# A change to a kernel

A Trainium2 kernel in Tile. Each change is traced through the code before it is run; then its result is given, and at the end why.

## The inputs

From the reference program:

~~~python
kernel_name = 'mk_decoder_preln_d2_seqx_r4_3fa9d4'
~~~

The reference program's inputs, by name, type and shape:

~~~text
x: float32 [32, 100, 256]
ctx_512: float32 [32, 361, 128]
L0_attn_Wq: float32 [16, 256, 64]
L0_attn_Wk: float32 [16, 256, 64]
L0_attn_Wv: float32 [16, 256, 64]
L0_attn_Wo: float32 [16, 64, 256]
L0_attn_bq: float32 [16, 64]
L0_attn_bk: float32 [16, 64]
L0_attn_bv: float32 [16, 64]
L0_attn_bo: float32 [256]
L0_xattn_Wq: float32 [256, 256]
L0_xattn_Wkv: float32 [512, 128]
L0_xattn_Wo: float32 [256, 256]
L0_ffn_gate_w: float32 [256, 8]
L0_ffn_Wg: float32 [8, 256, 704]
L0_ffn_Wu: float32 [8, 256, 704]
L0_ffn_Wd: float32 [8, 704, 256]
L0_ffn_Sg: float32 [256, 352]
L0_ffn_Su: float32 [256, 352]
L0_ffn_Sd: float32 [352, 256]
L1_attn_W1: float32 [256, 768]
L1_attn_b1: float32 [768]
L1_attn_W2: float32 [256, 256]
L1_attn_b2: float32 [256]
L1_xattn_Wq: float32 [256, 1024]
L1_xattn_Wk: float32 [128, 1024]
L1_xattn_Wv: float32 [128, 1024]
L1_xattn_Wo: float32 [1024, 256]
L1_xattn_bo: float32 [256]
L1_ffn_gate_weight: float32 [64, 256]
L1_ffn_e_bias: float32 [64]
L1_ffn_w1: float32 [64, 128, 256]
L1_ffn_w2: float32 [64, 256, 128]
L1_ffn_w3: float32 [64, 128, 256]
L1_ffn_shared_gate: float32 [256, 256]
L1_ffn_shared_up: float32 [256, 256]
L1_ffn_shared_down: float32 [256, 256]
~~~

## The kernel

This version passes the check below. Parts that the changes do not touch are left out, as marked.

~~~python
from contextlib import ExitStack
import concourse.bass as bass
import concourse.tile as tile
from concourse import mybir
from concourse._compat import with_exitstack
from concourse.masks import make_identity
F32 = mybir.dt.float32
I32 = mybir.dt.int32
U32 = mybir.dt.uint32
AF = mybir.ActivationFunctionType
ALU = mybir.AluOpType
AX = mybir.AxisListType
P = 128
NB = 32
T = 100
NT = NB * T
D = 256
NK = D // P
H = 16
L = 361
KC = 121
NKC = 3
LP = KC * NKC
CD = 128
E0, I0, IS0 = 8, 704, 352
E1, F1, FS1 = 64, 128, 256
TOPK, NG, TG, CAP = 8, 8, 4, 256
SCALE1 = 2.5
EPS = 1e-5
LOW = -3.0e38
class Kernel:
    def __init__(self, ctx, tc, a):
        self.ctx, self.tc, self.nc, self.a = ctx, tc, tc.nc, a
        nc = tc.nc
# ... lines 35 to 43 stand in the diff
            nc.sync.dma_start(self.x[:, 4 * g : 4 * g + 4, :], xd[:, 4 * g : 4 * g + 4, :])
# ... lines 45 to 60 stand in the diff
            self.nc.scalar.copy(out, in_)
        else:
            self.nc.vector.tensor_copy(out, in_)
    def mm(self, out, pairs):
        n = len(pairs)
        for i, (l, r) in enumerate(pairs):
            self.nc.tensor.matmul(out, lhsT=l, rhs=r, start=(i == 0), stop=(i == n - 1))
    def row_bias(self, pool, src, n, tag):
        t = pool.tile([P, n], F32, tag=tag, name=tag)
        self.nc.sync.dma_start(t, src.partition_broadcast(P))
        return t
    def mid(self, ap, n):
        p, f = ap.shape
        return ap.unsqueeze(1).to_broadcast([p, n, f])
    def last(self, ap, n):
        shape = list(ap.shape) + [n]
        return ap.unsqueeze(len(shape) - 1).to_broadcast(shape)
    def tri(self, pool, name, pattern, mult, on, off, base=0):
        t = pool.tile([T, T], F32, tag=name, name=name)
        self.nc.gpsimd.memset(t, on)
        self.nc.gpsimd.affine_select(
            out=t, in_=t, compare_op=ALU.is_ge, fill=off, base=base,
            pattern=[[pattern, T]], channel_multiplier=mult,
        )
        return t
    def layernorm(self, ph, bias=None, keep=None):
        nc, x = self.nc, self.x
        with self.tc.tile_pool(name=f"ln{ph}", bufs=1) as lp:
            st = lp.tile([T, NB, 6], F32, tag="st", name="st")
# ... lines 90 to 92 left out
            for g in range(0, NB, G):
                gs = slice(g, g + G)
                for b in range(g, g + G):
                    nc.vector.bn_stats(st[:, b, :], x[:, b, :])
                    nc.vector.bn_aggr(mv[:, b, :], st[:, b, :])
                nc.vector.tensor_scalar_add(rstd[:, gs], mv[:, gs, 1], EPS)
                nc.scalar.activation(rstd[:, gs], rstd[:, gs], AF.Sqrt)
                nc.vector.reciprocal(rstd[:, gs], rstd[:, gs])
                for b in range(g, g + G, 2):
                    xn = lp.tile([T, 2, D], F32, tag="xn", name="xn", bufs=3)
                    for j in range(2):
                        nc.vector.tensor_scalar(
                            xn[:, j, :], x[:, b + j, :], mv[:, b + j, 0:1], rstd[:, b + j : b + j + 1],
                            ALU.subtract, ALU.mult,
                        )
                        if bias is not None:
                            nc.gpsimd.tensor_tensor(
                                x[:, b + j, :], x[:, b + j, :], bias[:T, :], ALU.add
# ... lines 111 to 115 left out
                    pt = self.bank_t()[:, : NK * 2 * T].rearrange("p (k c) -> p k c", k=NK)
                    for k in range(NK):
                        for j in range(2):
                            nc.tensor.transpose(
                                pt[:, k, j * T : (j + 1) * T],
                                xn[:, j, k * P : (k + 1) * P], self.ident[:T, :T],
                            )
                    self.evac(self.xnT[:, :, b * T : (b + 2) * T], pt)
    def xn_of(self, k, b, n=1):
        return self.xnT[:, k, b * T : (b + n) * T]
    def scaled(self, pool, zT, pz, rz):
        nc = self.nc
        n = rz.shape[2]
        pt = self.bank_t()[:, : 4 * T].rearrange("p (c t) -> p c t", c=4)
        by_row = pool.tile([T, 4, n, P // n], F32, tag="by_row", name="by_row", bufs=2)
        nc.gpsimd.tensor_copy(by_row, self.last(rz, P // n))
        for c in range(4):
            nc.tensor.transpose(
                pt[:, c, :], by_row[:, c].rearrange("p h d -> p (h d)"), self.ident[:T, :T]
            )
        rT = pool.tile([P, 4, T], F32, tag="rT", name="rT", bufs=2)
        nc.scalar.copy(rT, pt)
        nc.vector.tensor_tensor(zT, pz, rT, ALU.mult)
    def out_proj(self, b, zT, wo):
        nc = self.nc
        po = self.bank_m()[:T, :D]
        self.mm(po, [(zT[:, c, :], wo[:, c, :]) for c in range(zT.shape[1])])
        nc.vector.tensor_tensor(self.x[:, b, :], po, self.x[:, b, :], ALU.add)
# ... lines 144 to 149 stand in the diff
            wq, wk, wv = (v.rearrange("p (k n) -> p k n", k=NK) for v in (wq, wk, wv))
            wo = wo.rearrange("p (c n) -> p c n", c=8)
            for t, n in ((wq, "wq0"), (wk, "wk0"), (wv, "wv0"), (wo, "wo0")):
                nc.sync.dma_start(t, a[n].rearrange("(k p) n -> p k n", p=P))
            cp = st.enter_context(tc.tile_pool(name="c0a", bufs=1))
            pool = st.enter_context(tc.tile_pool(name="p0a", bufs=2))
            bqk = cp.tile([P, 2, 8], F32, tag="bqk", name="bqk")
            nc.sync.dma_start(bqk[:, 0, :], a["bq0"])
            nc.sync.dma_start(bqk[:, 1, :], a["bk0"])
            bv = self.row_bias(cp, a["bv0"], 1024, "bv")
            bo = self.row_bias(cp, a["bo0"], D, "bo")
            keep = self.tri(cp, "keep", -1, 1, 1.0, 0.0)
            neg = self.tri(cp, "neg", -1, 1, 0.0, -100000.0)
            self.layernorm("0a", bias=bo)
            for b0 in range(0, NB, 2):
                qkT = []
                for s, ws in enumerate((wq, wk)):
                    t = pool.tile([P, 8, 2 * T], F32, tag=f"qk{s}", name=f"qk{s}")
                    for c in range(0, 8, 2):
                        pm = self.bank_m()[:, : 4 * T].rearrange("p (c t) -> p c t", c=2)
                        for j in range(2):
                            self.mm(pm[:, j, :], [
                                (ws[:, k, (c + j) * P : (c + j + 1) * P], self.xn_of(k, b0, 2))
                                for k in range(NK)
                            ])
                        for j in range(2):
                            if j:
                                nc.scalar.activation(
                                    t[:, c + j, :], pm[:, j, :], AF.Identity, bias=bqk[:, s, c + j : c + j + 1]
                                )
                            else:
                                nc.vector.tensor_scalar_add(
                                    t[:, c + j, :], pm[:, j, :], bqk[:, s, c + j : c + j + 1]
                                )
                    qkT.append(t)
                for b in (b0, b0 + 1):
                    self.l0_attn_batch(pool, b, (b - b0) * T, *qkT, wv, bv, wo, keep, neg)
    def l0_attn_batch(self, pool, b, at, qT, kT, wv, bv, wo, keep, neg):
        nc = self.nc
        cols = slice(at, at + T)
        v = pool.tile([T, 1024], F32, tag="v", name="v")
        for n in range(2):
            pm = self.bank_m()[:T, :]
            self.mm(pm, [(self.xn_of(k, b), wv[:, k, n * 512 : (n + 1) * 512]) for k in range(NK)])
            nc.vector.tensor_tensor(
                v[:, n * 512 : (n + 1) * 512], pm, bv[:T, n * 512 : (n + 1) * 512], ALU.add
            )
        zT = pool.tile([P, 8, T], F32, tag="zT", name="zT")
        for g in range(2):
            s = pool.tile([T, 2, 4, T], F32, tag="s", name="s", bufs=3)
            for j in range(2):
                r = slice(64 * j, 64 * j + 64)
                pq = self.bank_s()[:T, : 4 * T].rearrange("p (c t) -> p c t", c=4)
                for c in range(4):
                    self.mm(pq[:, c, :], [(qT[r, 4 * g + c, cols], kT[r, 4 * g + c, cols])])
                nc.vector.scalar_tensor_tensor(
                    s[:, j], pq, 0.125, self.mid(keep, 4), ALU.mult, ALU.mult
                )
            s8 = s.rearrange("p j c t -> p (j c) t")
            nc.gpsimd.tensor_tensor(s8, s8, self.mid(neg, 8), ALU.add)
            m = pool.tile([T, 8], F32, tag="m", name="m", bufs=3)
            nc.vector.tensor_reduce(m, s8, AX.X, ALU.max, negate=True)
            nc.gpsimd.tensor_tensor(s8, s8, self.last(m, T), ALU.add)
            nc.scalar.activation(s8, s8, AF.Exp)
            rz = pool.tile([T, 8], F32, tag="rz", name="rz", bufs=3)
            nc.vector.tensor_reduce(rz, s8, AX.X, ALU.add)
            nc.vector.reciprocal(rz, rz)
            pz = self.bank_z()[:, : 4 * T].rearrange("p (c t) -> p c t", c=4)
            for j in range(2):
                pt = self.bank_t()[:T, : 4 * T].rearrange("p (c t) -> p c t", c=4)
                for c in range(4):
                    nc.tensor.transpose(pt[:, c, :], s[:, j, c, :], self.ident[:T, :T])
                sT = pool.tile([T, 4, T], F32, tag="sT", name="sT", bufs=3)
                self.evac(sT, pt, 1 if j else 2)
                for c in range(4):
                    h = 2 * c + j
                    self.mm(
                        pz[64 * j : 64 * j + 64, c, :],
                        [(v[:, g * 512 + h * 64 : g * 512 + (h + 1) * 64], sT[:, c, :])],
# ... lines 229 to 332 stand in the diff
            wo = w[:, 4096:6144].rearrange("p (c n) -> p c n", c=8)
            nc.sync.dma_start(wq, a["xq1"].rearrange("(k p) n -> p k n", p=P))
            nc.sync.dma_start(wk, a["xk1"])
# ... lines 336 to 382 stand in the diff
            wv = w[:, 2048:2560].rearrange("p (k n) -> p k n", k=NK)
            wo = w[:, 2560:3584].rearrange("p (c n) -> p c n", c=4)
            for t, n in ((wk, "wk1"), (wq, "wq1"), (wv, "wv1"), (wo, "wo1")):
                nc.sync.dma_start(t, a[n].rearrange("(k p) n -> p k n", p=P))
            cp = st.enter_context(tc.tile_pool(name="c1a", bufs=1))
            pool = st.enter_context(tc.tile_pool(name="p1a", bufs=2))
            bqk = cp.tile([P, 2, 4], F32, tag="bqk", name="bqk")
            nc.sync.dma_start(bqk[:, 0, :], a["bq1"])
            nc.sync.dma_start(bqk[:, 1, :], a["bk1"])
            bv = self.row_bias(cp, a["bv1"], D, "bv")
            bo = self.row_bias(cp, a["bo1"], D, "bo")
            keep = self.tri(cp, "keepT", 1, -1, 1.0, 0.0)
            vs = self.padded_values(cp, 3, T, 1)
            self.layernorm("1a", bias=bo)
            for b0 in range(0, NB, 4):
                qkT = []
                for s, ws in enumerate((wq, wk)):
                    t = pool.tile([P, 4, 4 * T], F32, tag=f"qk{s}", name=f"qk{s}")
                    for c in range(4):
                        pm = self.bank_m()[:, : 4 * T]
                        self.mm(pm, [(ws[:, k, c * P : (c + 1) * P], self.xn_of(k, b0, 4)) for k in range(NK)])
                        nc.scalar.activation(t[:, c, :], pm, AF.Identity, bias=bqk[:, s, c : c + 1])
                    qkT.append(t)
                qT, kT = qkT
                for b in range(b0, b0 + 4):
                    at = slice((b - b0) * T, (b - b0 + 1) * T)
                    v = vs[b % 3][:, 0, :]
                    pm = self.bank_m()[:T, :D]
                    self.mm(pm, [(self.xn_of(k, b), wv[:, k, :]) for k in range(NK)])
                    nc.vector.tensor_tensor(
                        self.unpadded(v), *(t.rearrange("p (h d) -> p h d", h=H) for t in (pm, bv[:T, :])), ALU.add
                    )
                    pz = self.bank_z()[:, : 4 * T].rearrange("p (c t) -> p c t", c=4)
                    for j in range(4):
                        r = slice(32 * j, 32 * j + 32)
                        pq = self.bank_s()[:T, : 4 * T].rearrange("p (c t) -> p c t", c=4)
                        for c in range(4):
                            self.mm(pq[:, c, :], [(kT[r, c, at], qT[r, c, at])])
                        s = pool.tile([T, 4, T], F32, tag="s", name="s", bufs=4)
                        nc.vector.tensor_tensor(s, pq, self.mid(keep, 4), ALU.mult)
                        for c in range(4):
                            h = 4 * c + j
                            self.mm(pz[r, c, :], [(v[:, h * 32 : (h + 1) * 32], s[:, c, :])])
                    zT = pool.tile([P, 4, T], F32, tag="zT", name="zT")
                    nc.scalar.copy(zT, pz)
                    self.out_proj(b, zT, wo)
    def glu(self, pool, b0, wg, wu, wd, chunks, add):
        nc = self.nc
        n = len(chunks)
        hT = pool.tile([P, n, 4 * T], F32, tag="hT", name="hT")
        for i, (c0, c) in enumerate(chunks):
            pg, pu = self.bank_s()[:c, : 4 * T], self.bank_t()[:c, : 4 * T]
            for p, ws in ((pg, wg), (pu, wu)):
                self.mm(p, [(ws[:, k, c0 : c0 + c], self.xn_of(k, b0, 4)) for k in range(NK)])
            g = pool.tile([P, 4 * T], F32, tag="g", name="g", bufs=3)
            nc.scalar.activation(g[:c, :], pg, AF.Silu)
            nc.vector.tensor_tensor(hT[:c, i, :], pu, g[:c, :], ALU.mult)
        for b in range(b0, b0 + 4):
            pd = self.bank_m()[:T, :D]
            at = slice((b - b0) * T, (b - b0 + 1) * T)
            self.mm(pd, [(hT[:c, i, at], wd[:c, i, :]) for i, (_, c) in enumerate(chunks)])
            add(b, pd)
    def l0_ffn(self):
        nc, tc, a = self.nc, self.tc, self.a
        x = self.x
        chunks = [(c, min(P, I0 - c)) for c in range(0, I0, P)]
# ... lines 449 to 454 stand in the diff
            gw = cp.tile([P, NK, E0], F32, tag="gw", name="gw")
            nc.sync.dma_start(gw, a["gate0"].rearrange("(k p) n -> p k n", p=P))
            def load(g, u, d, width):
                wg = wp.tile([P, NK, I0], F32, tag="wg", name="wg")[:, :, :width]
                wu = wp.tile([P, NK, I0], F32, tag="wu", name="wu")[:, :, :width]
                wd = wp.tile([P, n, D], F32, tag="wd", name="wd")
                nc.sync.dma_start(wg, g.rearrange("(k p) i -> p k i", p=P))
                nc.sync.dma_start(wu, u.rearrange("(k p) i -> p k i", p=P))
                full = width // P
                nc.sync.dma_start(
                    wd[:, :full, :], d[: full * P, :].rearrange("(c p) n -> p c n", p=P)
                )
                nc.sync.dma_start(wd[: width - full * P, full, :], d[full * P :, :])
                return wg, wu, wd
            shared = load(a["sg0"], a["su0"], a["sd0"], IS0)
            self.layernorm("0f")
            pr = self.bank_z()[:T, : NB * E0].rearrange("p (b e) -> p b e", b=NB)
            for b in range(NB):
                self.mm(pr[:, b, :], [(self.xn_of(k, b), gw[:, k, :]) for k in range(NK)])
            lg = cp.tile([T, NB, E0], F32, tag="lg", name="lg")
            nc.vector.tensor_copy(lg, pr)
            top = cp.tile([T, NB, 8], F32, tag="top", name="top")
            ti = cp.tile([T, NB, 8], U32, tag="ti", name="ti")
# ... lines 478 to 480 left out
            tf = cp.tile([T, NB, 2], F32, tag="tf", name="tf")
            nc.vector.tensor_copy(tf, ti[:, :, 0:2])
            pr2 = cp.tile([T, 2, NB], F32, tag="pr2", name="pr2")
            nc.vector.tensor_tensor(pr2[:, 1, :], top[:, :, 1], top[:, :, 0], ALU.subtract)
            nc.scalar.activation(pr2[:, 1, :], pr2[:, 1, :], AF.Exp)
            nc.vector.tensor_scalar_add(pr2[:, 0, :], pr2[:, 1, :], 1.0)
            nc.vector.reciprocal(pr2[:, 0, :], pr2[:, 0, :])
            nc.vector.tensor_tensor(pr2[:, 1, :], pr2[:, 1, :], pr2[:, 0, :], ALU.mult)
            io = cp.tile([T, E0], F32, tag="io", name="io")
            nc.gpsimd.iota(io, pattern=[[1, E0]], base=0, channel_multiplier=0,
                           allow_small_or_imprecise_dtypes=True)
            comb = cp.tile([T, NB, E0], F32, tag="comb", name="comb")
            hot = cp.tile([T, NB, E0], F32, tag="hot", name="hot")
            for i, t in enumerate((comb, hot)):
                nc.vector.tensor_tensor(t, self.mid(io, NB), self.last(tf[:, :, i], E0), ALU.is_equal)
                nc.vector.tensor_tensor(t, t, self.last(pr2[:, i, :], E0), ALU.mult)
            nc.vector.tensor_tensor(comb, comb, hot, ALU.add)
            def plain(b, pd):
                nc.vector.tensor_tensor(x[:, b, :], pd, x[:, b, :], ALU.add)
            for b0 in range(0, NB, 4):
                self.glu(pool, b0, *shared, schunks, plain)
            for e in range(E0):
                w = load(a["wg0"][e], a["wu0"][e], a["wd0"][e], I0)
                def weighted(b, pd):
                    nc.vector.scalar_tensor_tensor(
                        x[:, b, :], pd, comb[:, b, e : e + 1], x[:, b, :], ALU.mult, ALU.add
                    )
                for b0 in range(0, NB, 4):
                    self.glu(pool, b0, *w, chunks, weighted)
    def l1_ffn(self):
# ... lines 511 to 516 stand in the diff
            w = self.wts.tile([P, 3584], F32, tag="wB", name="wB2")
            wg, wu, wd, gw = (
                w[:, o : o + m].rearrange("p (k n) -> p k n", k=NK)
                for o, m in ((0, 512), (512, 512), (1024, 512), (1536, 128))
            )
            for t, n in ((gw, "gate1"), (wg, "sg1"), (wu, "su1"), (wd, "sd1")):
                nc.sync.dma_start(t, a[n].rearrange("(k p) n -> p k n", p=P))
            cp = st.enter_context(tc.tile_pool(name="c1f", bufs=1))
            eb = self.row_bias(cp, a["e_bias1"], E1, "eb")
            self.layernorm("1f", keep=xn_d)
            slots = cp.tile([T, NB, TOPK], F32, tag="slots", name="slots")
            slot = cp.tile([T, NB, TOPK], I32, tag="slot", name="slot")
            wk = cp.tile([T, NB, TOPK], F32, tag="wk", name="wk")
            ids = cp.tile([P, 2, E1], I32, tag="ids", name="ids")
            def plain(b, pd):
                nc.vector.tensor_tensor(x[:, b, :], pd, x[:, b, :], ALU.add)
            with ExitStack() as rt:
                pool = rt.enter_context(tc.tile_pool(name="s1f", bufs=2))
                rp = rt.enter_context(tc.tile_pool(name="r1f", bufs=1))
                sc = self.scores(rp, gw)
                for b0 in range(0, NB, 4):
                    self.glu(pool, b0, wg, wu, wd, [(0, P), (P, P)], plain)
                self.route(rt, rp, sc, eb, slots, slot, wk, ids)
            pool = st.enter_context(tc.tile_pool(name="p1f", bufs=2))
            for e in range(E1):
# ... lines 542 to 545 left out
                xe = pool.tile([P, NK, CAP], F32, tag="xe", name="xe", bufs=3)
                pt = self.bank_t().rearrange("p (k s) -> p k s", k=NK)
                for s in range(2):
                    xg = pool.tile([P, D], F32, tag="xg", name="xg", bufs=8)
                    nc.gpsimd.indirect_dma_start(
                        out=xg, out_offset=None, in_=xn_d[:, :],
                        in_offset=bass.IndirectOffsetOnAxis(ap=ids[:, s, e : e + 1], axis=0),
                        bounds_check=NT - 1, oob_is_err=True,
                    )
                    for k in range(NK):
                        nc.tensor.transpose(
                            pt[:, k, s * P : (s + 1) * P], xg[:, k * P : (k + 1) * P], self.ident
                        )
                self.evac(xe, pt)
                ph = self.bank_s()
                for i in range(2):
                    self.mm(
                        ph[:, i * CAP : (i + 1) * CAP],
                        [(we[:, (2 * i + k) * P : (2 * i + k + 1) * P], xe[:, k, :]) for k in range(NK)],
# ... lines 565 to 568 left out
                nc.vector.tensor_tensor(hT, ph[:, CAP:], g, ALU.mult)
                py = self.bank_m()
                for s in range(2):
                    self.mm(py[:, s * D : (s + 1) * D], [(hT[:, s * P : (s + 1) * P], we[:, 512:])])
                y = pool.tile([P, 2, D], F32, tag="ye", name="ye", bufs=3)
                self.evac(y, py.rearrange("p (s d) -> p s d", s=2))
# ... lines 575 to 578 left out
            for b in range(NB):
                for k in range(TOPK):
                    y = pool.tile([T, D], F32, tag="yk", name="yk", bufs=16)
                    nc.gpsimd.indirect_dma_start(
                        out=y, out_offset=None, in_=ye_d[:, :],
                        in_offset=bass.IndirectOffsetOnAxis(ap=slot[:, b, k : k + 1], axis=0),
                        bounds_check=E1 * CAP - 1, oob_is_err=True,
                    )
                    nc.vector.scalar_tensor_tensor(
                        x[:, b, :], y, wk[:, b, k : k + 1], x[:, b, :], ALU.mult, ALU.add
# ... lines 589 to 591 left out
    def scores(self, rp, gw):
        sc = rp.tile([T, NB, E1], F32, tag="sc", name="sc")
        for b0 in range(0, NB, 8):
            pr = self.bank_m()[:T, :].rearrange("p (b e) -> p b e", b=8)
            for j in range(8):
                self.mm(pr[:, j, :], [(self.xn_of(k, b0 + j), gw[:, k, :]) for k in range(NK)])
            self.nc.scalar.activation(sc[:, b0 : b0 + 8, :], pr, AF.Sigmoid)
        return sc
    def route(self, rt, rp, sc, eb, slots, slot, wk, ids):
        nc, tc = self.nc, self.tc
        r2 = rt.enter_context(tc.tile_pool(name="q1f", bufs=2))
        def t3(name, *shape, dt=F32):
            return rp.tile([T, NB, *shape], dt, tag=name, name=name)
        sfc = t3("sfc", E1)
        nc.vector.tensor_tensor(sfc, sc, self.mid(eb[:T, :], NB), ALU.add)
# ... lines 607 to 626 left out
        nc.gpsimd.iota(io, pattern=[[1, E1]], base=0, channel_multiplier=0,
                       allow_small_or_imprecise_dtypes=True)
# ... lines 629 to 649 left out
        before = self.tri(rp, "before", 1, -1, 1.0, 0.0, base=-1)
# ... lines 651 to 656 left out
        nc.gpsimd.iota(rev, pattern=[[-1, NT]], base=NT, channel_multiplier=0,
                       allow_small_or_imprecise_dtypes=True)
        pos = rp.tile([T, NB, TOPK], F32, tag="pos", name="pos")
        for b in range(NB):
# ... lines 661 to 663 left out
            if b % 4 == 3:
                at = slice((b - 3) * T, (b + 1) * T)
# ... lines 666 to 681 left out
        first = rp.tile([E1, CAP], F32, tag="first", name="first")
# ... lines 683 to 690 left out
        pt = self.bank_t()[:, : 2 * E1].rearrange("p (s e) -> p s e", s=2)
# ... lines 692 to 715 left out
def _laid_out(i):
# ... lines 717 to 727 left out
    ctx = np.zeros((CD, NB, LP), i["ctx_512"].dtype)
# ... lines 729 to 792 left out
~~~

## The check

Each version is built for the chip and then run in the instruction-level simulator with its race detector on. The run must end, and the outputs must be finite and agree with the reference within bounds. A version can fail by a data race, a semaphore race, a deadlock, NaN or inf, wrong values, a read of memory that it has not written, or a refusal by the build. The simulator fills memory that was never written with NaN and refuses most reads of bytes that still belong to an earlier tile. Tile gives a tile its slot at its first write; tiles of one tag take their slots in the order in which the code first writes them, while other ready work may be reordered; a deadlock over slots is found when the kernel is built.

## Change 1, to the kernel above

~~~diff
--- before.py
+++ after.py
@@ -35,9 +35,6 @@
         self.n_evac = 0
         self.const = ctx.enter_context(tc.tile_pool(name="const", bufs=1))
         self.wts = ctx.enter_context(tc.tile_pool(name="wts", bufs=1))
-        self.ps = ctx.enter_context(
-            tc.tile_pool(name="ps", bufs=1, space=bass.MemoryType.PSUM)
-        )
         self.x = self.const.tile([T, NB, D], F32, tag="x", name="x_sb")
         xd = a["x"].rearrange("b t d -> t b d")
         for g in range(8):
@@ -45,16 +42,21 @@
         self.xnT = self.const.tile([P, NK, NT], F32, tag="xnT", name="xnT")
         self.ident = self.const.tile([P, P], F32, tag="ident", name="ident")
         make_identity(nc, self.ident)
-    def bank(self, tag, bufs):
-        return self.ps.tile([P, 512], F32, tag=tag, name=f"ps_{tag}", bufs=bufs)
+    def banks(self, name, **n):
+        self.n_banks = n
+        return self.tc.tile_pool(name=f"ps{name}", bufs=1, space=bass.MemoryType.PSUM)
+    def bank(self, tag):
+        if tag not in self.n_banks:
+            tag = "t"
+        return self.psum.tile([P, 512], F32, tag=tag, name=f"ps_{tag}", bufs=self.n_banks[tag])
     def bank_s(self):
-        return self.bank("s", 3)
+        return self.bank("s")
     def bank_t(self):
-        return self.bank("t", 2)
+        return self.bank("t")
     def bank_m(self):
-        return self.bank("m", 2)
+        return self.bank("m")
     def bank_z(self):
-        return self.bank("z", 1)
+        return self.bank("z")
     def evac(self, out, in_, act_of=2):
         self.n_evac += 1
         if act_of and self.n_evac % act_of == 0:
@@ -144,6 +146,7 @@
     def l0_attn(self):
         nc, tc, a = self.nc, self.tc, self.a
         with ExitStack() as st:
+            self.psum = st.enter_context(self.banks("l0a", s=3, t=2, m=2, z=1))
             wp = self.wts
             w = wp.tile([P, 8192], F32, tag="wA", name="wA0")
             wq, wk, wv, wo = (w[:, i * 2048 : (i + 1) * 2048] for i in range(4))
@@ -229,104 +232,200 @@
                     )
             self.scaled(pool, zT[:, 4 * g : 4 * g + 4, :], pz, rz.rearrange("p (j c) -> p c j", j=2))
         self.out_proj(b, zT, wo)
-    def xattn_probs(self, b):
-        self.pe = [b.tile([T, LP], F32, tag=f"pe{i}", name=f"pe{i}") for i in range(4)]
+    def probs(self, tiles):
+        self.pe = tiles
         for t in self.pe:
             self.nc.gpsimd.memset(t[:, L:], 0.0)
         self.n_pe = 0
-    def padded_values(self, pool, n, p, chunks):
-        vs = [pool.tile([p, chunks, H * 32], F32, tag=f"v{i}", name=f"v{i}") for i in range(n)]
-        for v in vs:
-            self.nc.gpsimd.memset(v, 0.0)
-        return vs
-    def unpadded(self, v):
-        return v.rearrange("p (h d) -> p h d", h=H)[:, :, :16]
-    def xattn_batch(self, pool, q_of, k_of, v, rows, zT):
+    def bank_p(self):
+        return self.bank("t")
+    def xattn_stream(self, lay):
         nc = self.nc
-        per = P // rows
-        sums = pool.tile([T, H], F32, tag="sums", name="sums")
-        e, eT, pz = {}, {}, {}
-        def scores(h):
-            ps = self.bank_s()[:T, :L]
-            self.mm(ps, [(q_of(h), k_of(h))])
-            m = pool.tile([T, 1], F32, tag="m", name="m", bufs=4)
-            nc.vector.tensor_reduce(m, ps, AX.X, ALU.max, negate=True)
-            e[h] = self.pe[self.n_pe % len(self.pe)]
-            self.n_pe += 1
-            nc.scalar.activation(e[h][:, :L], ps, AF.Exp, bias=m, accum_out=sums[:, h : h + 1])
-        def turn(h):
-            pt = self.bank_t()[:KC, : NKC * T].rearrange("p (c t) -> p c t", c=NKC)
+        GS, STEPS = 4, 4
+        n_all = NB * STEPS
+        e, eT, sums = {}, {}, {}
+        def scores(n):
+            b, g = divmod(n, STEPS)
+            if g == 0:
+                sums[b] = lay.pool.tile([T, H], F32, tag="sums", name="sums", bufs=3)
+            ps = []
+            for i in range(GS):
+                p = self.bank("s")[:T, :L]
+                q, k = lay.qk(b, GS * g + i)
+                self.mm(p, [(q, k)])
+                ps.append(p)
+            for i in range(GS):
+                h = GS * g + i
+                m = lay.pool.tile([T, 1], F32, tag="m", name="m", bufs=8)
+                nc.vector.tensor_reduce(m, ps[i], AX.X, ALU.max, negate=True)
+                t = self.pe[self.n_pe % len(self.pe)]
+                self.n_pe += 1
+                nc.scalar.activation(
+                    t[:, :L], ps[i], AF.Exp, bias=m, accum_out=sums[b][:, h : h + 1]
+                )
+                e[n, i] = t
+        def turn(n):
+            for i in range(GS):
+                pt = self.bank_p()[:KC, : NKC * T].rearrange("p (c t) -> p c t", c=NKC)
+                for c in range(NKC):
+                    nc.tensor.transpose(
+                        pt[:, c, :], e[n, i][:, c * KC : (c + 1) * KC], self.ident[:T, :T]
+                    )
+                eT[n, i] = lay.pool.tile([KC, NKC, T], F32, tag="eT", name="eT", bufs=8)
+                self.evac(eT[n, i], pt, 3)
+                del e[n, i]
+        def values(n):
+            b, g = divmod(n, STEPS)
+            if g % lay.z_steps == 0:
+                lay.pz = self.bank_z()[:, : lay.z_chunks * T].rearrange(
+                    "p (c t) -> p c t", c=lay.z_chunks
+                )
             for c in range(NKC):
-                nc.tensor.transpose(pt[:, c, :], e[h][:, c * KC : (c + 1) * KC], self.ident[:T, :T])
-            eT[h] = pool.tile([KC, NKC, T], F32, tag="eT", name="eT", bufs=4)
-            self.evac(eT[h], pt, 3)
-        def values(h):
-            c, j = divmod(h, per)
-            if h % (4 * per) == 0:
-                pz[0] = self.bank_z()[:, : 4 * T].rearrange("p (c t) -> p c t", c=4)
-            self.mm(
-                pz[0][j * rows : (j + 1) * rows, c % 4, :],
-                [(v[:, i, h * rows : (h + 1) * rows], eT[h][:, i, :]) for i in range(NKC)],
+                for i in range(GS):
+                    h = GS * g + i
+                    out, v, first, last = lay.zv(b, h, c)
+                    nc.tensor.matmul(out, lhsT=v, rhs=eT[n, i][:, c, :], start=first, stop=last)
+            for i in range(GS):
+                del eT[n, i]
+            if g % lay.z_steps == lay.z_steps - 1:
+                lay.z_done(b, g // lay.z_steps)
+        with self.tc.manual_schedule(engines={mybir.EngineType.PE}):
+            lay.begin()
+            for n in range(n_all + 4):
+                if n < n_all:
+                    scores(n)
+                lay.between(n, sums)
+                if 0 <= n - 1 < n_all:
+                    turn(n - 1)
+                if 0 <= n - 2 < n_all:
+                    values(n - 2)
+    def row_scale(self, pool, r, n):
+        nc = self.nc
+        per = r.shape[1] // n
+        by_row = pool.tile([T, n, per, P // per], F32, tag="by_row", name="by_row", bufs=2)
+        nc.gpsimd.tensor_copy(by_row, self.last(r.rearrange("t (c h) -> t c h", c=n), P // per))
+        pt = self.bank_p()[:, : n * T].rearrange("p (c t) -> p c t", c=n)
+        for c in range(n):
+            nc.tensor.transpose(
+                pt[:, c, :], by_row[:, c].rearrange("p h d -> p (h d)"), self.ident[:T, :T]
             )
-            if h % (4 * per) < 4 * per - 1:
-                return
-            rz = pool.tile([T, 4, per], F32, tag="rz", name="rz")
-            nc.vector.reciprocal(
-                rz.rearrange("p c j -> p (c j)"), sums[:, h + 1 - 4 * per : h + 1]
-            )
-            self.scaled(pool, zT[:, c - 3 : c + 1, :], pz[0], rz)
-        for h in range(H + 2):
-            for step, at in ((scores, h), (turn, h - 1), (values, h - 2)):
-                if 0 <= at < H:
-                    step(at)
+        rT = pool.tile([P, n, T], F32, tag="rT", name="rT", bufs=2)
+        nc.scalar.copy(rT, pt)
+        return rT
     def l0_xattn(self):
         nc, tc, a = self.nc, self.tc, self.a
         with ExitStack() as st:
+            self.psum = st.enter_context(self.banks("l0x", s=4, t=3, z=1))
             w = self.wts.tile([P, 3584], F32, tag="wB", name="wB0")
-            wq = w[:, :1024].rearrange("p (k n) -> p k n", k=NK)
-            wk, wv = w[:, 1024:1536], w[:, 1536:1792]
-            wo = w[:, 1792:2816].rearrange("p (c n) -> p c n", c=4)
-            nc.sync.dma_start(wq, a["xq0"].rearrange("(k p) n -> p k n", p=P))
-            nc.sync.dma_start(wk, a["xk0"])
+            wq = w[:, :512].rearrange("p (k n) -> p k n", k=NK)
+            wk, wv = w[:, 512:768], w[:, 768:1024]
+            wo = w[:, 1024:1536].rearrange("p (c n) -> p c n", c=2)
+            def heads(t):
+                return t.rearrange("p (h d) -> p h d", h=H)
+            xq = a["xq0"].rearrange("(k p) (h e) -> k p h e", p=P, e=32)
+            for k in range(NK):
+                nc.sync.dma_start(heads(wq[:, k, :]), xq[k, :, :, :16])
+            nc.sync.dma_start(heads(wk), a["xk0"].rearrange("p (h e) -> p h e", e=32)[:, :, :16])
             nc.sync.dma_start(wv, a["xv0"])
-            nc.sync.dma_start(wo, a["xo0"].rearrange("(k p) n -> p k n", p=P))
+            for h in range(H):
+                nc.sync.dma_start(
+                    wo[16 * (h % 8) : 16 * (h % 8) + 16, h // 8, :], a["xo0"][32 * h : 32 * h + 16, :]
+                )
             cp = st.enter_context(tc.tile_pool(name="c0x", bufs=1))
-            self.xattn_probs(cp)
-            vs = self.padded_values(cp, 3, KC, NKC)
+            self.probs([cp.tile([T, LP], F32, tag=f"pe{i}", name=f"pe{i}") for i in range(8)])
+            row = cp.tile([P, 1], I32, tag="row", name="row")
+            nc.gpsimd.iota(row, pattern=[[0, 1]], base=0, channel_multiplier=1)
+            nc.vector.tensor_single_scalar(row, row, 16, op=ALU.bitwise_and)
+            odd = cp.tile([P, 2], F32, tag="odd", name="odd")
+            nc.vector.tensor_copy(odd[:, 1:2], row)
+            nc.vector.tensor_scalar_mul(odd[:, 1:2], odd[:, 1:2], 0.25 / 16)
+            nc.vector.tensor_scalar(odd[:, 0:1], odd[:, 1:2], -1.0, 0.25, ALU.mult, ALU.add)
+            vs = [cp.tile([KC, NKC, H, 32], F32, tag=f"v{i}", name=f"v{i}") for i in range(3)]
+            for v in vs:
+                nc.gpsimd.memset(v, 0.0)
             pool = st.enter_context(tc.tile_pool(name="p0x", bufs=2))
             self.layernorm("0x")
-            for b0 in range(0, NB, 4):
-                qT = pool.tile([P, 4, 4 * T], F32, tag="qT", name="qT")
-                for c in range(4):
-                    pm = self.bank_m()[:, : 4 * T]
-                    self.mm(pm, [(wq[:, k, c * P : (c + 1) * P], self.xn_of(k, b0, 4)) for k in range(NK)])
-                    nc.vector.tensor_scalar_mul(qT[:, c, :], pm, 0.25)
-                for b in range(b0, b0 + 4):
-                    cT = pool.tile([CD, LP], F32, tag="cT", name="cT", bufs=3)
-                    nc.sync.dma_start(cT, a["ctxT"][:, b, :])
-                    kT = pool.tile([P, 4, L], F32, tag="kT", name="kT")
-                    for c in range(4):
-                        pm = self.bank_m()[:, :L]
-                        self.mm(pm, [(wk[:, c * P : (c + 1) * P], cT[:, :L])])
-                        self.evac(kT[:, c, :], pm)
-                    v = vs[b % 3]
+            me = self
+            class Lay:
+                z_steps, z_chunks = 4, 2
+                def __init__(s):
+                    s.pool, s.q, s.k, s.zT, s.ctx = pool, {}, {}, {}, {}
+                def load(s, b):
+                    s.ctx[b] = pool.tile([CD, LP], F32, tag="cT", name="cT", bufs=3)
+                    nc.sync.dma_start(s.ctx[b], a["ctxT"][:, b, :])
+                def queries(s, b0, c):
+                    if c == 0:
+                        s.q[b0 // 4] = pool.tile([P, 2, 2, 4 * T], F32, tag="qT", name="qT")
+                    pm = me.bank_p()[:, : 4 * T]
+                    me.mm(pm, [(wq[:, k, c * P : (c + 1) * P], me.xn_of(k, b0, 4)) for k in range(NK)])
+                    q = s.q[b0 // 4]
+                    nc.vector.tensor_scalar(q[:, 0, c, :], pm, odd[:, 0:1], None, ALU.mult)
+                    nc.scalar.activation(q[:, 1, c, :], pm, AF.Copy, scale=odd[:, 1:2])
+                def keys(s, b, c):
+                    if c == 0:
+                        s.k[b] = pool.tile([P, 2, L], F32, tag="kT", name="kT")
+                    pm = me.bank_p()[:, :L]
+                    me.mm(pm, [(wk[:, c * P : (c + 1) * P], s.ctx[b][:, :L])])
+                    me.evac(s.k[b][:, c, :], pm)
+                def vals(s, b, c):
+                    pm = me.bank_p()[:KC, :D]
+                    me.mm(pm, [(s.ctx[b][:, c * KC : (c + 1) * KC], wv)])
+                    pv = pm.rearrange("p (h j d) -> p h j d", j=2, d=16)
+                    v = vs[b % 3][:, c].rearrange("p (h j) e -> p h j e", j=2)
+                    for j in range(2):
+                        me.evac(v[:, :, j, 16 * j : 16 * j + 16], pv[:, :, j, :])
+                @staticmethod
+                def place(h):
+                    g, i = divmod(h, 4)
+                    return g // 2, i, g % 2
+                def qk(s, b, h):
+                    c, r, j = s.place(h)
+                    rows = slice(32 * r, 32 * r + 32)
+                    at = slice((b % 4) * T, (b % 4 + 1) * T)
+                    return s.q[b // 4][rows, j, c, at], s.k[b][rows, c, :]
+                def zv(s, b, h, i):
+                    c, r, j = s.place(h)
+                    head = 8 * c + 2 * r + j
+                    return (
+                        s.pz[32 * r : 32 * r + 32, c, :], vs[b % 3][:, i, head, :],
+                        j == 0 and i == 0, j == 1 and i == NKC - 1,
+                    )
+                def begin(s):
+                    s.load(0)
+                    s.load(1)
+                    for c in range(2):
+                        s.queries(0, c)
+                    for c in range(2):
+                        s.keys(0, c)
                     for c in range(NKC):
-                        pm = self.bank_m()[:KC, :D]
-                        self.mm(pm, [(cT[:, c * KC : (c + 1) * KC], wv)])
-                        self.evac(self.unpadded(v[:, c, :]), pm.rearrange("p (h d) -> p h d", h=H))
-                    at = slice((b - b0) * T, (b - b0 + 1) * T)
-                    rows = [slice(32 * j, 32 * j + 32) for j in range(4)]
-                    zT = pool.tile([P, 4, T], F32, tag="zT", name="zT")
-                    self.xattn_batch(
-                        pool,
-                        lambda h: qT[rows[h % 4], h // 4, at],
-                        lambda h: kT[rows[h % 4], h // 4, :],
-                        v, 32, zT,
-                    )
-                    self.out_proj(b, zT, wo)
+                        s.vals(0, c)
+                def between(s, n, sums):
+                    b, g = divmod(n, 4)
+                    if b + 1 < NB:
+                        if g == 0 and b + 2 < NB:
+                            s.load(b + 2)
+                        if g < 2:
+                            s.keys(b + 1, g)
+                            if (b + 1) % 4 == 0:
+                                s.queries(b + 1, g)
+                        if g > 0:
+                            s.vals(b + 1, g - 1)
+                    if g == 1 and b > 0:
+                        r = pool.tile([T, 2, 4, 2], F32, tag="r", name="r")
+                        nc.vector.reciprocal(
+                            r, sums.pop(b - 1).rearrange("t (c j r) -> t c r j", c=2, j=2)
+                        )
+                        s.rT = me.row_scale(pool, r.rearrange("t c r j -> t (c r j)"), 2)
+                    if g == 3 and b > 0:
+                        me.out_proj(b - 1, s.zT.pop(b - 1), wo)
+                def z_done(s, b, part):
+                    s.zT[b] = pool.tile([P, 2, T], F32, tag="zT", name="zT")
+                    nc.vector.tensor_tensor(s.zT[b], s.pz, s.rT, ALU.mult)
+            self.xattn_stream(Lay())
     def l1_xattn(self):
         nc, tc, a = self.nc, self.tc, self.a
         with ExitStack() as st:
+            self.psum = st.enter_context(self.banks("l1x", s=4, t=3, z=1))
             w = self.wts.tile([P, 8192], F32, tag="wA", name="wA1")
             wq = w[:, :2048].rearrange("p (k n) -> p k n", k=NK)
             wk, wv = w[:, 2048:3072], w[:, 3072:4096]
@@ -336,47 +435,97 @@
             nc.sync.dma_start(wv, a["xv1"])
             nc.sync.dma_start(wo, a["xo1"].rearrange("(k p) n -> p k n", p=P))
             cp = st.enter_context(tc.tile_pool(name="c1x", bufs=1))
-            self.xattn_probs(cp)
+            wb = self.wts.tile([P, 3584], F32, tag="wB", name="wBx")
+            self.probs([wb[:T, i * LP : (i + 1) * LP] for i in range(8)])
             bo = self.row_bias(cp, a["xbo1"], D, "bo")
             pool = st.enter_context(tc.tile_pool(name="p1x", bufs=2))
             self.layernorm("1x", bias=bo)
-            for b0 in range(0, NB, 2):
-                qT = pool.tile([P, 8, 2 * T], F32, tag="qT", name="qT")
-                for c in range(0, 8, 2):
-                    pm = self.bank_m()[:, : 4 * T].rearrange("p (c t) -> p c t", c=2)
+            me = self
+            class Lay:
+                z_steps, z_chunks = 2, 4
+                def __init__(s):
+                    s.pool, s.q, s.k, s.v, s.zT, s.ctx = pool, {}, {}, {}, {}, {}
+                def load(s, b):
+                    s.ctx[b] = pool.tile([CD, LP], F32, tag="cT", name="cT", bufs=3)
+                    nc.sync.dma_start(s.ctx[b], a["ctxT"][:, b, :])
+                def queries(s, b0, c):
+                    if c == 0:
+                        s.q[b0 // 2] = pool.tile([P, 8, 2 * T], F32, tag="qT", name="qT")
+                    pm = me.bank_p()[:, : 4 * T].rearrange("p (c t) -> p c t", c=2)
                     for j in range(2):
-                        self.mm(pm[:, j, :], [
-                            (wq[:, k, (c + j) * P : (c + j + 1) * P], self.xn_of(k, b0, 2))
+                        me.mm(pm[:, j, :], [
+                            (wq[:, k, (c + j) * P : (c + j + 1) * P], me.xn_of(k, b0, 2))
                             for k in range(NK)
                         ])
-                    nc.vector.tensor_scalar_mul(qT[:, c : c + 2, :], pm, 0.125)
-                for b in (b0, b0 + 1):
-                    cT = pool.tile([CD, LP], F32, tag="cT", name="cT", bufs=3)
-                    nc.sync.dma_start(cT, a["ctxT"][:, b, :])
-                    kT = pool.tile([P, 8, L], F32, tag="kT", name="kT")
+                    nc.vector.tensor_scalar_mul(s.q[b0 // 2][:, c : c + 2, :], pm, 0.125)
+                def keys(s, b, c):
+                    if c == 0:
+                        s.k[b] = pool.tile([P, 8, L], F32, tag="kT", name="kT")
+                    pm = me.bank_p()[:, :L]
+                    me.mm(pm, [(wk[:, c * P : (c + 1) * P], s.ctx[b][:, :L])])
+                    me.evac(s.k[b][:, c, :], pm)
+                def vals(s, b, i):
+                    c, n = divmod(i, 2)
+                    if i == 0:
+                        s.v[b] = pool.tile([KC, NKC, 1024], F32, tag="v", name="v")
+                    pm = me.bank_p()[:KC, :]
+                    me.mm(pm, [(s.ctx[b][:, c * KC : (c + 1) * KC], wv[:, n * 512 : (n + 1) * 512])])
+                    me.evac(s.v[b][:, c, n * 512 : (n + 1) * 512], pm)
+                def qk(s, b, h):
+                    rows = slice(64 * (h % 2), 64 * (h % 2) + 64)
+                    at = slice((b % 2) * T, (b % 2 + 1) * T)
+                    return s.q[b // 2][rows, h // 2, at], s.k[b][rows, h // 2, :]
+                def zv(s, b, h, i):
+                    j, c = h % 2, (h // 2) % 4
+                    return (
+                        s.pz[64 * j : 64 * j + 64, c, :], s.v[b][:, i, h * 64 : (h + 1) * 64],
+                        i == 0, i == NKC - 1,
+                    )
+                def begin(s):
+                    s.load(0)
+                    s.load(1)
+                    for c in range(0, 8, 2):
+                        s.queries(0, c)
                     for c in range(8):
-                        pm = self.bank_m()[:, :L]
-                        self.mm(pm, [(wk[:, c * P : (c + 1) * P], cT[:, :L])])
-                        self.evac(kT[:, c, :], pm)
-                    v = pool.tile([KC, NKC, 1024], F32, tag="v", name="v")
-                    for c in range(NKC):
-                        for n in range(2):
-                            pm = self.bank_m()[:KC, :]
-                            self.mm(pm, [(cT[:, c * KC : (c + 1) * KC], wv[:, n * 512 : (n + 1) * 512])])
-                            self.evac(v[:, c, n * 512 : (n + 1) * 512], pm)
-                    at = slice((b - b0) * T, (b - b0 + 1) * T)
-                    rows = [slice(64 * j, 64 * j + 64) for j in range(2)]
-                    zT = pool.tile([P, 8, T], F32, tag="zT", name="zT")
-                    self.xattn_batch(
-                        pool,
-                        lambda h: qT[rows[h % 2], h // 2, at],
-                        lambda h: kT[rows[h % 2], h // 2, :],
-                        v, 64, zT,
-                    )
-                    self.out_proj(b, zT, wo)
+                        s.keys(0, c)
+                    for i in range(6):
+                        s.vals(0, i)
+                def between(s, n, sums):
+                    b, g = divmod(n, 4)
+                    if b + 1 < NB:
+                        if g == 0 and b + 2 < NB:
+                            s.load(b + 2)
+                        for c in (2 * g, 2 * g + 1):
+                            s.keys(b + 1, c)
+                        for i in ((0,), (1, 2), (3,), (4, 5))[g]:
+                            s.vals(b + 1, i)
+                        if (b + 1) % 2 == 0:
+                            s.queries(b + 1, 2 * g)
+                    part, of = {3: (0, b), 1: (1, b - 1)}.get(g, (0, -1))
+                    if 0 <= of < NB:
+                        r = pool.tile([T, 8], F32, tag="r", name="r")
+                        nc.vector.reciprocal(r, sums[of][:, 8 * part : 8 * part + 8])
+                        s.rT = me.row_scale(pool, r, 4)
+                    if g == 2 and b > 0:
+                        me.out_proj(b - 1, s.zT.pop(b - 1), wo)
+                def z_done(s, b, part):
+                    if part == 0:
+                        s.zT[b] = pool.tile([P, 8, T], F32, tag="zT", name="zT")
+                    nc.vector.tensor_tensor(
+                        s.zT[b][:, 4 * part : 4 * part + 4, :], s.pz, s.rT, ALU.mult
+                    )
+            self.xattn_stream(Lay())
+    def padded_values(self, pool, n, p, chunks):
+        vs = [pool.tile([p, chunks, H * 32], F32, tag=f"v{i}", name=f"v{i}") for i in range(n)]
+        for v in vs:
+            self.nc.gpsimd.memset(v, 0.0)
+        return vs
+    def unpadded(self, v):
+        return v.rearrange("p (h d) -> p h d", h=H)[:, :, :16]
     def l1_attn(self):
         nc, tc, a = self.nc, self.tc, self.a
         with ExitStack() as st:
+            self.psum = st.enter_context(self.banks("l1a", s=3, t=2, m=2, z=1))
             w = self.wts.tile([P, 3584], F32, tag="wB", name="wB1")
             wk = w[:, :1024].rearrange("p (k n) -> p k n", k=NK)
             wq = w[:, 1024:2048].rearrange("p (k n) -> p k n", k=NK)
@@ -449,6 +598,7 @@
         schunks = [(c, min(P, IS0 - c)) for c in range(0, IS0, P)]
         n = len(chunks)
         with ExitStack() as st:
+            self.psum = st.enter_context(self.banks("l0f", s=3, t=2, m=2, z=1))
             cp = st.enter_context(tc.tile_pool(name="c0f", bufs=1))
             wp = st.enter_context(tc.tile_pool(name="w0f", bufs=2))
             pool = st.enter_context(tc.tile_pool(name="p0f", bufs=2))
@@ -511,6 +661,7 @@
         nc, tc, a = self.nc, self.tc, self.a
         x = self.x
         with ExitStack() as st:
+            self.psum = st.enter_context(self.banks("l1f", s=3, t=2, m=2, z=1))
             dram = st.enter_context(tc.tile_pool(name="dram", bufs=1, space=bass.MemoryType.DRAM))
             xn_d = dram.tile([NT, D], F32, tag="xn_d", name="xn_d")
             ye_d = dram.tile([E1 * CAP, D], F32, tag="ye_d", name="ye_d")
~~~

### Trace

1. The hunks.
 - Init and `banks`/`bank`: one PSUM pool per phase. A tag absent from `n_banks` falls back to "t".
 - `l0_attn`, `l1_attn`, `l0_ffn`, `l1_ffn`: pool s=3, t=2, m=2, z=1.
 - `probs`, `xattn_stream`, `row_scale`: a pipeline of four heads per step, PE order fixed by `manual_schedule`; tags "sums" 3, "m" 8, "eT" 8, "by_row" 2, "rT" 2.
 - `l0_xattn`: weights packed to 16 columns a head, mask `odd`, eight `pe`, three `v`; PSUM s=4, t=3, z=1.
 - `l1_xattn`: `pe` taken from `wBx`; tags "qT", "kT", "v", "zT", "r" in pool `p1x` (bufs=2), "cT" 3; PSUM s=4, t=3, z=1.
 - `padded_values` and `unpadded` move.

2. PSUM space. Each pool sums to 8 tiles of [P, 512] fp32, 2 KiB a partition each. The Trainium skill's PSUM page gives 8 banks, so each phase fits exactly. In the xattn phases `bank_m()` from `out_proj` and `bank_p()` both take "t", which has 3 banks. `layernorm` uses `bank_t`, also present. Closed.

3. SBUF in `l1_xattn`. Persistent: x 32 KiB, xnT 25 KiB, wA 32 KiB, wB 14 KiB, ident 0.5 KiB. Pool: kT 2×11552 B, v 2×12288 B, qT 2×6400 B, eT 8×1200 B, zT 2×3200 B, cT 3×1452 B, by_row 2×2048 B, rT 2×1600 B. That is near 190 KiB, clear of the roughly 208 usable. The eight `pe` slices of wBx take 8×363 = 2904 of 3584 columns.

4. Packing in `l0_xattn`. Does head order agree everywhere? `place(h)` gives c=h//8, j=(h//4)%2, r=h%4, true head 8c+2r+j. wq column 16·head puts it in chunk c at row 32r+16j. `row & 16` gives 0 or 16, so `odd[:,1]` is 0 or 0.25 and `odd[:,0]` the complement; the masked q cancels the neighbour's key rows. `v[:, :, j, 16j:16j+16]` puts the head's values in the right half of its 32 columns, the rest being memset to 0. z row 32r+16j+d equals the wo row 16·(head%8)+d. The sums columns are (c j r), and `t (c j r) -> t c r j` reorders them to match. Closed by those index lines.

5. Accumulation in `l0_xattn`. Step g=0 opens r=0..3 at c=0, each in its own quadrant. g=1 (j=1) adds with no start and closes. g=2 starts c=1 only after c=0 has closed. One group is open per bank × quadrant. Closed.

6. Scheduling of `l0_xattn`. `vals(b+1)` writes `vs[(b+1)%3]`, while b and b-1 use the other two. `keys(b+1)` at n=4b needs the kT slot of b-1, last read by `scores(4b-1)`, earlier in PE order. `turn(n-1)` needs four eT while step n-2's four live: 8 in all. rT for b-1 is made at n=4b+1 before `values(4b-1)`, and `out_proj` follows at n=4b+3. The last trips, n=129 and n=131, finish b=31. No cycle.

7. Slots of "v" in `l1_xattn`. `s.v[b] = pool.tile([KC, NKC, 1024], F32, tag="v", name="v")` has no bufs, so it has 2 slots. Is v[b-1] free when v[b+1] is first written? `between` calls `vals(b+1, 0)` at g=0, that is n=4b. But `values(n - 2)` trails: v[b-1] is read by `values(4b-2)` at n=4b and by `values(4b-1)` at n=4b+1, both after that `between`. So the evacuation into v[b+1] cannot start until PE reaches the end of step 4b+1. Waiting alone is not a cycle; whether PE can get there depends on the "t" banks.

8. By hand for b=1, the first reuse (v[0] and v[1] hold both slots).
 - n=4: `scores(4)`; `keys(2,0)`, `keys(2,1)` evacuate into kT[2], whose slot is free since `scores(3)`. `vals(2,0)`: its matmul fills a "t" bank, and its evac is the first write of v[2], needing v[0]'s slot. Held "t" banks: 1. `queries(2,0)`, the four transposes of `turn(3)` and then `values(2)` rotate through the other two.
 - n=5: `scores(5)`; `keys(2,2)`, `keys(2,3)` pass. The tuple `((0,), (1, 2), (3,), (4, 5))[1]` calls `vals(2,1)` and `vals(2,2)`; both evacuate into v[2]. Held: 3 of 3.
 - Still n=5, `(b + 1) % 2 == 0` holds, so `queries(2, 2)` asks `bank_p()` for a "t" bank. None is free. After it `row_scale` and `turn(4)` want more.
 - `values(3)`, the last reader of v[0], stands after all of these.

9. Can reordering break the cycle? DVE and ACT work may be reordered, but all three pending evacuations need v[2]'s slot. On PE, `manual_schedule(engines={mybir.EngineType.PE})` around the stream holds the written order, so `values(3)` cannot pass `queries(2,2)`. The cycle is: queries(2,2) waits for a "t" bank, which waits for an evac into v[2], which waits for the release of v[0], which waits for values(3), which waits for queries(2,2). A build-time slot deadlock results.

10. Remaining places in `l1_xattn`: the z accumulation. `values` runs kv chunk c outermost and heads inside. In step 0, h=0 (j=0, c=0) and h=2 (j=0, c=1) write `pz[0:64, 0]` and `pz[0:64, 1]`, both with `first` at i=0. The PSUM page states that a second `first_mm` clears the open group's bits over the whole bank × quadrants. So h=0's second chunk overwrites its first chunk, and h=1 suffers likewise from h=3. On a chip a third of the keys would be lost for half the heads: finite wrong values.

11. The other `l1_xattn` rings close. zT of b is first written at n=4b+3 and consumed at n=4b+6; two slots suffice. cT with 3 slots covers b to b+2. qT with 2 slots covers a pair ahead. rT for part 0 is made at n=4b+3 before `values(4b+1)`.

12. Ranking. The slot cycle of steps 7 to 9 is certain under the fixed PE order and would be found at build. The bit-clearing of step 10 is also certain but needs a run. The forecast is a deadlock, with step 10's fault standing behind it.

Verdict before the run: it deadlocks (chance of passing: 3 in 100).

### Result

The version deadlocked.

~~~text
DeadlockException: Deadlock detected!
Tile wB2_33506 (needed by I-33507, InstDMACopy from kernel.py::674) is waiting for a slot of tag 'wB' of pool 'wts' (bufs=1); all of that tag's slots are held by wBx_22964.
Tile cT_24211 (needed by I-24212, InstDMACopy from kernel.py::450) is waiting for a slot of tag 'cT' (without tag= or offset=, a tile's tag is its name) of pool 'p1x' (bufs=3); all of that tag's slots are held by cT_23333, cT_23570, cT_23903.
Tile v_23579 (needed by I-23582, InstTensorCopy from kernel.py::65) is waiting for a slot of tag 'v' (without tag= or offset=, a tile's tag is its name) of pool 'p1x' (bufs=2); all of that tag's slots are held by v_23293, v_23342.
Tile ps_t_23659 (needed by I-23660, InstMatmult from kernel.py::69) is waiting for a slot of tag 't' of pool 'psl1x' (bufs=3); all of that tag's slots are held by ps_t_23580, ps_t_23653, ps_t_23656.
If the tiles on a line above must be live at the same time, raise bufs= for their tag or give some of them another tag.
  line 941, in kernel: with tile.TileContext(nc) as tc:
~~~

## Trying a fix

Steps 7 to 9 name the cycle: v_23579 waits on v_23293 and v_23342, while ps_t_23580, ps_t_23653 and ps_t_23656 fill tag 't'. The `vals` calls must follow `values(4b-1)`; a third slot costs 12 KiB. Step 10's overwrite also needs mending: each head's group must close first.

~~~diff
--- before.py
+++ after.py
@@ -281,7 +281,7 @@
                     "p (c t) -> p c t", c=lay.z_chunks
                 )
-            for c in range(NKC):
-                for i in range(GS):
-                    h = GS * g + i
+            for i in range(GS):
+                h = GS * g + i
+                for c in range(NKC):
                     out, v, first, last = lay.zv(b, h, c)
                     nc.tensor.matmul(out, lhsT=v, rhs=eT[n, i][:, c, :], start=first, stop=last)
@@ -498,5 +498,5 @@
                         for c in (2 * g, 2 * g + 1):
                             s.keys(b + 1, c)
-                        for i in ((0,), (1, 2), (3,), (4, 5))[g]:
+                        for i in ((), (), (0, 1, 2), (3, 4, 5))[g]:
                             s.vals(b + 1, i)
                         if (b + 1) % 2 == 0:
~~~

v[b+1] is now first written at n=4b+2, after `values(4b-1)` at n=4b+1, and is complete at n=4b+3, before `values(4b+4)` at n=4b+6. Two slots suffice and no space is added. Each head finishes its three chunks before the next `first`; `l0_xattn` keeps its order per quadrant. The busier g=2 step still rotates three 't' banks whose readers can run. The remaining risk is a fault in code that the deadlock kept from running. Chance of passing: 83 in 100.

The patched version passed the check.

The build ends without a deadlock and the outputs agree; it was not run on a chip. Both faults are cured. Neither hunk ran alone, so step 10's overwrite was never observed. "must follow" is too strong: holding only one "t" bank until `values(4b-1)` breaks the cycle. "each head's group must close first" holds only per quadrant, and only where the next head's group opens with `first_mm`. The patch gives up the earlier `vals` and the interleaving of heads, in `l0_xattn` too.

## Why change 1 failed

A PE order that is pinned must not place an instruction that needs a slot ahead of the one whose completion frees it. That rule comes from the code and the message. The passing kernel had the same two-slot `v`, but each batch's values matmuls were written before the next batch's evacuations, and PE was not pinned.

For step 10 the rule is the PSUM page's: a second `first_mm` clears an open group's bits in the same bank × quadrant.

On a chip. The build stops while the instructions are being ordered, so no program exists and nothing reaches a chip.

The trace in hindsight. Steps 7 to 9 decided it; the message confirms the two `v` slots, the three "t" banks and the matmul waiting for a fourth.

Step 8 is false in "the four transposes of `turn(3)` and then `values(2)` rotate through the other two": `turn(3)` makes 12 transposes into four "t" tiles, and `values(2)` writes `bank_z()`, not "t". The held count of 3 stands.

The deadlock bears out step 9's reading that PE order is kept.

To carry over. When a software pipeline pins PE order and prefetches into a ring, compare the step of each first write with the step of the last read of the tile it replaces, and count the PSUM banks held by evacuations waiting in between.
